# A change to a kernel

A Trainium2 kernel in raw Bass. Each change is traced through the code before it is run; then its result is given, and at the end why.

## The inputs

From the reference program:

~~~python
kernel_name = 'mk_macaron_d1_jaxref_r8_cd50b3'
~~~

The reference program's inputs, by name, type and shape:

~~~text
L0_attn_x: float32 [8, 512, 128]
L0_attn_time_mix_k: float32 [1, 1, 128]
L0_attn_time_mix_v: float32 [1, 1, 128]
L0_attn_time_mix_r: float32 [1, 1, 128]
L0_attn_time_decay: float32 [128]
L0_attn_time_first: float32 [128]
L0_attn_Wk: float32 [128, 128]
L0_attn_Wv: float32 [128, 128]
L0_attn_Wr: float32 [128, 128]
L0_attn_Wo: float32 [128, 128]
L0_ffn_gate_w: float32 [128, 8]
L0_ffn_w1: float32 [8, 128, 512]
L0_ffn_w3: float32 [8, 128, 512]
L0_ffn_w2: float32 [8, 512, 128]
~~~

## The kernel

This version passes the check below.

~~~python
from collections import Counter
from contextlib import ExitStack
import concourse.bass as bass
from concourse import mybir
ALU = mybir.AluOpType
ACT = mybir.ActivationFunctionType
AX = mybir.AxisListType
F32 = mybir.dt.float32
F16 = mybir.dt.float16
BF16 = mybir.dt.bfloat16
I32 = mybir.dt.int32
U8 = mybir.dt.uint8
P = 128
B, S, D = 8, 512, 128
E, F, TOPK = 8, 512, 2
FC = F // P
JU = S // P
UNITS = (3, 3, 2)
GROUPS = len(UNITS)
U0 = tuple(sum(UNITS[:g]) for g in range(GROUPS))
UG = max(UNITS)
JG = UG * JU
T = 256
TH = T // P
NT = tuple((u * S * TOPK + E * (T - 1)) // T for u in UNITS)
RUNS = 2 * GROUPS
START = tuple(sum(NT[q % GROUPS] for q in range(r)) for r in range(RUNS + 1))
TILES = START[RUNS]
HALVES = 2 * TILES
EPS = 1e-5
WS = 64.0
MAGIC = 0x5F3759DF
NEG = -1e30
BIG = 3e38
WRING = 4
XSLOTS = 3
SLOTS = 2
RING = 2 * SLOTS
LOOPED = 148
NORM = [("stats", 0), ("rsqrt", 1), ("norm", 2), ("hi", 3), ("lo", 4), ("turn", 4), ("xnT", 5), ("logits", 6),
        ("keep", 7)]
MIX = [("combine", 0), ("mstats", 1), ("mrsqrt", 2), ("mnorm", 3), ("hi_m", 4), ("lo_m", 5), ("turn_m", 6),
       ("xT", 7), ("pk", 8), ("k", 9), ("pv", 9), ("v", 10), ("pr", 10), ("peak", 10), ("gaps", 11), ("r", 11),
       ("exps", 12), ("exps2", 12), ("sum_a", 14), ("sum_b", 15), ("weigh", 16), ("total", 17), ("divide", 18),
       ("divide2", 19), ("att", 20), ("out", 21), ("add", 22)]
CHOOSE = [("pick", 0), ("pick2", 1), ("count", 2), ("place", 3), ("place2", 4), ("scatter", 5), ("tiles", 5), ("weights", 6)]
ATT = [step for step, _ in MIX].index("att") + 1
HOLDS = [("turn", "A", "xnT"), ("turn_m", "A", "xT"), ("pv", "A", "v"), ("out", "A", "add"), ("count", "A", "place2"),
         ("logits", "B", "keep"), ("pk", "B", "k"), ("pr", "B", "r"), ("count", "B", "place"),
         ("norm", "xn", "lo"), ("mnorm", "xn", "lo_m"), ("xnT", "xnT", "keep"), ("pick", "routing", "weights"),
         ("peak", "gaps", "exps2"), ("exps", "exps", "total"), ("sum_a", "sums", "att")]
COST = {"dve": {"combine": 1.5, "stats": 1.2, "mstats": 1.2, "rsqrt": 1.5, "mrsqrt": 1.5, "norm": 1.3, "mnorm": 1.3,
                "lo": 0.6, "lo_m": 0.6, "peak": 1.2, "gaps": 1.4, "sum_a": 1.2, "sum_b": 1.2, "weigh": 1.2,
                "total": 1.2, "divide": 1.5, "divide2": 1.7, "att": 1.5, "add": 0.6, "pick": 1.3, "pick2": 1.3,
                "place": 2.2, "place2": 1.2, "tiles": 0.8, "weights": 0.9},
        "act": {"hi": 0.5, "hi_m": 0.5, "xnT": 0.5, "keep": 0.2, "xT": 1.0, "k": 0.5, "v": 0.5, "r": 0.5,
                "exps": 1.7, "exps2": 1.7, "count": 2.6}}
ROOM = {"dve": 2.9, "act": 4}
def make_plan():
    chains = []
    def chain(steps, run, b, first, follows=()):
        chains.append((steps, run, b, first, list(follows), []))
        return chains[-1]
    def route(run, normed):
        chain(CHOOSE, run, 0, 0, normed)
    for run in range(1, GROUPS):
        route(run, [chain(NORM, run, b, 0) for b in range(UNITS[run])])
    for g in range(GROUPS):
        stored = 2 * START[g + 1] + 2
        mixed = [chain(MIX, g, b, stored + 3 + 4 * b) for b in range(UNITS[g])]
        route(GROUPS + g, [chain(NORM, GROUPS + g, b, 0, [mixed[b]]) for b in range(UNITS[g])])
    for g in range(GROUPS - 1):
        stored = 2 * START[GROUPS + g + 1] + 2
        for b in range(UNITS[g]):
            chain([("combine", 0), ("write", 3)], GROUPS + g, b, stored + 3 + 4 * b)
    first = range(UNITS[0])
    plan = [(-1, "stats", 0, b) for b in first] + [(-1, "rsqrt", 0, 0)]
    plan += [(-1, "norm", 0, b) for b in first]
    plan += [(-1, step, 0, b) for b in first for step in ("turn", "xnT", "logits", "keep")]
    plan += [(-1, "hi", 0, b) for b in first] + [(-1, "pick", 0, 0), (-1, "pick2", 0, 0), (-1, "count", 0, 0)]
    plan += [(-1, "lo", 0, b) for b in first]
    plan += [(-1, step, 0, 0) for step, _ in CHOOSE[3:]]
    held = {}
    for half in range(HALVES):
        load, wanted = Counter(), set()
        for g in range(RUNS - 1):
            if half == 2 * START[g + 1] + 2:
                plan += [(half, "gather", g, b) for b in range(UNITS[g % GROUPS])]
        for k, (steps, run, b, start, follows, done) in enumerate(chains):
            lane = [c for c in chains[:k] if c[0] is steps]
            while len(done) < len(steps):
                step, at = steps[len(done)]
                due = done[-1] + at - steps[len(done) - 1][1] if done else start
                takes = [what for name, what, _ in HOLDS if name == step]
                frees = [what for _, what, name in HOLDS if name == step]
                if (half < due or any(len(c[5]) <= len(done) for c in lane[-1:])
                        or any(len(c[5]) < len(c[0]) or c[5][-1] >= half for c in follows)):
                    break
                if wanted & set(takes):
                    break
                if any(held.get(what) is not None for what in takes if what not in frees):
                    wanted.update(takes)
                    break
                if (step == "xT" and any(c[5] and len(c[5]) < ATT for c in lane[:-1])
                        or step == "keep" and any(len(c[5]) < 2 or c[5][1] >= half for c in chains
                                                  if c[0] is CHOOSE and c[1] < run)
                        or any(load[eng] and load[eng] + COST[eng].get(step, 0) > ROOM[eng] for eng in COST
                               if step in COST[eng])):
                    break
                for what in frees:
                    held[what] = None
                for what in takes:
                    held[what] = k
                for eng in COST:
                    load[eng] += COST[eng].get(step, 0)
                done.append(half)
                plan.append((half, step, run, b))
    assert all(len(c[5]) == len(c[0]) for c in chains)
    last = [(HALVES, step, RUNS - 1, b) for step in ("gather", "combine", "write") for b in range(UNITS[-1])]
    return plan + last
PLAN = make_plan()
def count(steps, upto):
    order = [p[1:] for p in PLAN if p[1] in steps]
    return order.index(upto) + 1
def wait(eng, sem, value):
    if not isinstance(value, int) or value > 0:
        eng.wait_ge(sem, value)
def in_order(eng, half, step, halves, before_halves=None):
    for _, name, run, b in (p for p in PLAN if p[0] < 0):
        step(name, run, b)
    if before_halves:
        before_halves()
    for n in range(LOOPED):
        half(n, n % RING)
        for _, name, run, b in (p for p in PLAN if p[0] == n):
            step(name, run, b)
    at = LOOPED
    stops = sorted({-(-p[0] // RING) * RING for p in PLAN if LOOPED <= p[0] < HALVES} | {halves})
    for stop in stops:
        if stop > at:
            with eng.Fori(at // RING, stop // RING) as i:
                for k in range(RING):
                    half(i * RING + k, k)
            at = stop
        for _, name, run, b in (p for p in PLAN if LOOPED <= p[0] < HALVES and -(-p[0] // RING) * RING == stop):
            step(name, run, b)
def last_steps(step):
    for _, name, run, b in (p for p in PLAN if p[0] == HALVES):
        step(name, run, b)
def macaron_kernel(nc, x, channel_vecs, att_w, gate, w1, w3, w2, out):
    with ExitStack() as ctx:
        def sb(name, shape, dt=F32):
            return ctx.enter_context(nc.sbuf_tensor(name, shape, dt))
        def ps(name, shape, dt=F32):
            return ctx.enter_context(nc.psum_tensor(name, shape, dt))
        def sem(name):
            return ctx.enter_context(nc.semaphore(name))
        rows_in = [nc.dram_tensor(f"rows_in{g}", (NT[g] * T, 2 * D), F16, kind="Internal").ap() for g in range(GROUPS)]
        rows_out = [nc.dram_tensor(f"rows_out{g}", (NT[g] * T, D), F32, kind="Internal").ap() for g in range(GROUPS)]
        xres = sb("xres", [P, B * JU, D])
        up_w = sb("up_w", [P, E, 4, F], F16)
        down_w = sb("down_w", [P, E, FC, D])
        stage_w = sb("stage_w", [P, 2, WRING, F])
        gate_w = sb("gate_w", [P, E])
        att_raw = sb("att_raw", [P, 4, D])
        qkv_f = sb("qkv_f", [P, 6, D])
        qkv_w = sb("qkv_w", [P, 6, 2, D], F16)
        vecs = sb("vecs", [P, 5])
        omix = sb("omix", [P, 3])
        wdec = sb("wdec", [P, 2])
        wfull = sb("wfull", [P, S])
        ident = sb("ident", [P, P])
        ident16 = sb("ident16", [P, P], F16)
        upper = sb("upper", [P, P], BF16)
        ones16 = sb("ones16", [P, P], BF16)
        zrow = sb("zrow", [P, 2 * D], F16)
        e_desc = sb("e_desc", [P, JG, E])
        t_iota = sb("t_iota", [P, max(NT), E])
        stats = sb("stats", [P, JU, 6])
        mv = sb("mv", [P, B, JU, 2])
        var = sb("var", [P, B, JU])
        bits = sb("bits", [P, B, JU], I32)
        rstd = sb("rstd", [P, B, JU])
        nwt = sb("nwt", [P, B, JU])
        xn = sb("xn", [P, XSLOTS, JU, D])
        parts = sb("parts", [P, B * JU, 2 * D], F16)
        xnT = sb("xnT", [P, S])
        logit = sb("logit", [P, JG, E])
        rt = [sb(f"rt{i}", [P, JG, E]) for i in range(3)]
        pick = [sb(f"pick{i}", [P, JG, E]) for i in range(2)]
        mx = [sb(f"mx{i}", [P, JG]) for i in range(2)]
        kx = sb("kx", [P, JG])
        chosen = sb("chosen", [P, JG, E], BF16)
        cnt = sb("cnt", [P, E * JG])
        run_s = sb("run_s", [P, E * JG])
        one_s = sb("one_s", [P, E * JG])
        ne = sb("ne", [P, 6, E])
        nei = sb("nei", [P, E], I32)
        tcmp = sb("tcmp", [P, max(NT), E])
        teid = sb("teid", [P, TILES + 1])
        slotf = sb("slotf", [P, 2, JG])
        slot = sb("slot", [P, 2, B * JU], I32)
        wts = sb("wts", [P, 2, B * JU])
        ed = sb("ed", [P, 2, JG])
        eid = sb("eid", [P, TILES], I32)
        rin = sb("rin", [P, SLOTS, TH, 2 * D], F16)
        rT = sb("rT", [P, SLOTS, 2, T], F16)
        sil = sb("sil", [P, 2, FC // 2 * T])
        h = sb("h", [P, RING, FC // 2, T])
        yrow = sb("yrow", [P, SLOTS, TH, D])
        yg = sb("yg", [P, UG, TOPK, JU, D])
        xT = sb("xT", [P, 2, 2, S + 2], F16)
        kk = sb("kk", [P, 2, S])
        vv = sb("vv", [P, 2, S])
        tr = sb("tr", [P, 2, S])
        pp = sb("pp", [P, S + 1])
        dd = sb("dd", [P, S])
        mn = sb("mn", [P, 2, S])
        mxx = sb("mxx", [P, 2, S])
        e1 = sb("e1", [P, 2, S])
        e2 = sb("e2", [P, 2, S])
        kv = sb("kv", [P, S])
        aa = sb("aa", [P, S + 1])
        bb = sb("bb", [P, S + 1])
        num = sb("num", [P, S])
        den = sb("den", [P, S])
        tm = sb("tm", [P, S])
        att = sb("att", [P, S])
        pa = [ps(f"pa{q}", [P, FC // 2 * T]) for q in range(2)]
        pb = [ps(f"pb{q}", [P, FC // 2 * T]) for q in range(2)]
        pT = ps("pT", [P, 2, T], F16)
        py = ps("py", [P, TH, D])
        bkA = ps("bkA", [P, S])
        bkB = ps("bkB", [P, S])
        s_x = [sem(f"x_in{g}") for g in range(GROUPS)]
        s_small = sem("small_in")
        s_stage = [sem(f"stage_in{i}") for i in range(WRING)]
        s_w2 = sem("w2_in")
        s_zrow = sem("zrow_made")
        s_fill = [sem(f"rows_zeroed{g}") for g in range(GROUPS)]
        s_const = sem("const_made")
        s_uphi = sem("up_hi_made")
        s_uplo = sem("up_lo_made")
        s_qf = sem("qkv_folded")
        s_qhi = sem("qkv_hi_made")
        s_qlo = sem("qkv_lo_made")
        s_wexp = sem("decay_exp_made")
        s_chain = sem("dve_chain")
        s_xn = sem("xn_made")
        s_hi = sem("parts_hi_made")
        s_lo = sem("parts_lo_made")
        s_afull = sem("bankA_full")
        s_aread = sem("bankA_read")
        s_bfull = sem("bankB_full")
        s_bread = sem("bankB_read")
        s_chosen = sem("chosen_made")
        s_ed = sem("gap_exp_made")
        s_slots = sem("slots_made")
        s_eid = sem("tile_experts_made")
        s_scat = [sem(f"scattered{g}") for g in range(GROUPS)]
        s_rin = [sem(f"tile_in{i}") for i in range(SLOTS)]
        s_turn = sem("tile_turned")
        s_rT = sem("tile_copied")
        s_up = sem("up_done")
        s_sil = sem("silu_done")
        s_h = sem("h_made")
        s_y = sem("down_done")
        s_yrow = sem("y_copied")
        s_yst = [sem(f"y_stored{i}") for i in range(SLOTS)]
        s_gat = [sem(f"gathered{b}") for b in range(UG)]
        s_comb = sem("combined")
        s_min = sem("minmax_made")
        s_exp = sem("exps_made")
        s_sums = sem("sums_made")
        s_att = sem("att_made")
        s_out = sem("out_stored")
        block = ctx.enter_context(nc.Block())
        A_STEPS = ("turn", "turn_m", "pv", "out", "count")
        B_STEPS = ("logits", "pk", "pr", "count")
        NORMS = ("norm", "mnorm")
        SPLITS = {"norm": "hi", "mnorm": "hi_m"}
        def units(run, b):
            u = U0[run % GROUPS] + b
            return u, slice(u * JU, (u + 1) * JU)
        def tile_of(n, k):
            return (n - k) // 2 + k // 2, k // 2
        def xn_slot(name, run, b):
            return (count(NORMS, (name, run, b)) - 1) % XSLOTS
        @block.sync
        def _(sp):
            xv = x.rearrange("b (j p) d -> p (b j) d", p=P)
            ov = out.rearrange("b (j p) d -> p (b j) d", p=P)
            for u in range(UNITS[0]):
                sp.dma_start(xres[:, u * JU:(u + 1) * JU, :], xv[:, u * JU:(u + 1) * JU, :]).then_inc(s_x[0], 16)
            sp.dma_start(gate_w[:], gate).then_inc(s_small, 16)
            sp.dma_start(vecs[:], channel_vecs).then_inc(s_small, 16)
            sp.dma_start(att_raw[:], att_w).then_inc(s_small, 16)
            def fill(g):
                sp.dma_start(rows_in[g].rearrange("(p r) c -> p r c", p=P),
                             zrow[:, None, :].to_broadcast([P, NT[g] * TH, 2 * D])).then_inc(s_fill[g], 16)
            sp.wait_ge(s_zrow, 1)
            fill(0)
            def stage(k, e):
                for n, a in enumerate((w1, w3)):
                    sp.dma_start(stage_w[:, n, k, :], a[bass.ds(e, 1), :, :].rearrange("e d f -> d (e f)")
                                 ).then_inc(s_stage[k], 16)
            for k in range(WRING):
                stage(k, k)
            sp.dma_start(down_w[:], w2.rearrange("e (c p) d -> p e c d", p=P)).then_inc(s_w2, 16)
            for g in range(1, GROUPS):
                js = slice(U0[g] * JU, (U0[g] + UNITS[g]) * JU)
                sp.dma_start(xres[:, js, :], xv[:, js, :]).then_inc(s_x[g], 16)
                fill(g)
            for e in range(WRING, E):
                sp.wait_ge(s_uplo, e - WRING + 1)
                stage(e % WRING, e)
            def rows(tensors, t):
                run = max(r for r in range(RUNS) if START[r] <= t)
                i = t - START[run]
                return tensors[run % GROUPS][i * T:(i + 1) * T, :].rearrange("(h p) c -> p h c", p=P)
            def load(t):
                if t in START:
                    run = START.index(t)
                    sp.wait_ge(s_scat[run % GROUPS], 16 * TOPK * JU * UNITS[run % GROUPS] * (run // GROUPS + 1))
                wait(sp, s_turn, t - SLOTS + 1)
                sp.dma_start(rin[:, t % SLOTS, :, :], rows(rows_in, t)).then_inc(s_rin[t % SLOTS], 16)
            def store(t):
                sp.wait_ge(s_yrow, t + 1)
                sp.dma_start(rows(rows_out, t), yrow[:, t % SLOTS, :, :]).then_inc(s_yst[t % SLOTS], 16)
            def step(name, run, b):
                if name == "write":
                    u, js = units(run, b)
                    sp.wait_ge(s_comb, count(("combine",), ("combine", run, b)))
                    sp.dma_start(ov[:, js, :], xres[:, js, :]).then_inc(s_out, 16)
            for t in range(SLOTS):
                load(t)
            for t in range(TILES + 1):
                if t + SLOTS < TILES:
                    load(t + SLOTS)
                if t >= 1:
                    store(t - 1)
                for _, name, run, b in (p for p in PLAN if p[0] in (2 * t, 2 * t + 1)):
                    step(name, run, b)
            sp.wait_ge(s_out, 16 * B)
        @block.gpsimd
        def _(pool):
            pool.memset(ident[:], 0.0).then_inc(s_const, 1)
            pool.memset(upper[:], 0.0).then_inc(s_const, 1)
            pool.wait_ge(s_const, 2)
            pool.affine_select(out=ident[:], in_=ident[:], compare_op=ALU.not_equal, fill=1.0, base=0,
                               pattern=[[-1, P]], channel_multiplier=1).then_inc(s_const, 1)
            pool.affine_select(out=upper[:], in_=upper[:], compare_op=ALU.is_ge, fill=1.0, base=0,
                               pattern=[[-1, P]], channel_multiplier=1).then_inc(s_const, 1)
            pool.wait_ge(s_const, 4)
            pool.tensor_copy(ident16[:], ident[:]).then_inc(s_const, 1)
            pool.iota(e_desc[:], [[0, JG], [-1, E]], E, 0, allow_small_or_imprecise_dtypes=True).then_inc(s_const, 1)
            pool.iota(t_iota[:], [[1, max(NT)], [0, E]], 0, 0, allow_small_or_imprecise_dtypes=True).then_inc(s_const, 1)
            for _, name, run, b in PLAN:
                g = run % GROUPS
                if name == "scatter":
                    pool.wait_ge(s_slots, run + 1)
                    pool.wait_ge(s_lo, max(count(("lo", "lo_m"), ("lo", run, i)) for i in range(UNITS[g])))
                    if run < GROUPS:
                        pool.wait_ge(s_fill[g], 16)
                    for j in range(U0[g] * JU, (U0[g] + UNITS[g]) * JU):
                        for c in range(TOPK):
                            pool.indirect_dma_start(
                                rows_in[g][:], bass.IndirectOffsetOnAxis(ap=slot[:, c, j:j + 1], axis=0),
                                parts[:, j, :], None).then_inc(s_scat[g], 16)
                if name == "gather":
                    if b == 0:
                        for k in range(SLOTS):
                            pool.wait_ge(s_yst[k], 16 * len(range(k, START[run + 1], SLOTS)))
                    before = [p[1:] for p in PLAN if p[1] == "gather" and p[3] == b]
                    if before.index((name, run, b)):
                        _, last_run, _ = before[before.index((name, run, b)) - 1]
                        pool.wait_ge(s_comb, count(("combine",), ("combine", last_run, b)))
                    for j in range(JU):
                        for c in range(TOPK):
                            pool.indirect_dma_start(
                                yg[:, b, c, j, :], None, rows_out[g][:],
                                bass.IndirectOffsetOnAxis(ap=slot[:, c, (U0[g] + b) * JU + j:(U0[g] + b) * JU + j + 1], axis=0)
                            ).then_inc(s_gat[b], 16)
        @block.scalar
        def _(act):
            act.wait_ge(s_small, 16 * 3)
            act.activation(wdec[:, 0:1], vecs[:, 3:4], ACT.Exp).then_inc(s_wexp, 1)
            def split_weights():
                with act.Fori(0, E // WRING) as i:
                    for k in range(WRING):
                        act.wait_ge(s_stage[k], 32 * i + 32)
                        act.activation(up_w[:, bass.ds(i * WRING + k, 1), 0::2, :].rearrange("p e a f -> p (e a) f"),
                                       stage_w[:, :, k, :], ACT.Copy, scale=WS).then_inc(s_uphi, 1)
                act.wait_ge(s_qf, 1)
                act.activation(qkv_w[:, :, 0, :], qkv_f[:], ACT.Copy, scale=WS).then_inc(s_qhi, 1)
            def copy_T(t, slot, halves_done=0):
                act.wait_ge(s_turn, t + 1)
                wait(act, s_up, halves_done)
                act.activation(rT[:, slot, :, :], pT[:], ACT.Copy).then_inc(s_rT, 1)
            def copy_y(t, slot, rounds):
                act.wait_ge(s_y, 2 * t + 2)
                wait(act, s_yst[slot], 16 * rounds)
                act.activation(yrow[:, slot, :, :], py[:], ACT.Copy).then_inc(s_yrow, 1)
            def half(n, k):
                t, slot = tile_of(n, k)
                if k % 2 == 0 and not (isinstance(n, int) and n == HALVES - 2):
                    copy_T(t + 1, (slot + 1) % SLOTS, n)
                act.wait_ge(s_up, n + 1)
                act.activation(sil[:, k % 2, :], pa[k % 2][:], ACT.Silu, scale=1.0 / WS).then_inc(s_sil, 1)
                if k % 2 and not (isinstance(n, int) and n == 1):
                    copy_y(t - 1, (slot - 1) % SLOTS, (n - k - (RING if k == 1 else 0)) // RING)
            def step(name, run, b):
                u, js = units(run, b)
                me = (name, run, b)
                if name in ("hi", "hi_m"):
                    src = ("norm" if name == "hi" else "mnorm", run, b)
                    act.wait_ge(s_xn, count(NORMS, src))
                    act.activation(parts[:, js, 0:D], xn[:, xn_slot(*src), :, :], ACT.Copy).then_inc(s_hi, 1)
                if name == "xnT":
                    act.wait_ge(s_afull, count(A_STEPS, ("turn", run, b)))
                    wait(act, s_bfull, count(("xnT",), me) and last_logits(run, b))
                    act.activation(xnT[:], bkA[:], ACT.Copy).then_inc(s_aread, 1)
                if name == "keep":
                    act.wait_ge(s_bfull, count(B_STEPS, ("logits", run, b)))
                    wait(act, s_chosen, run)
                    act.activation(logit[:, b * JU:(b + 1) * JU, :],
                                   bkB[:, 0:JU * E].rearrange("p (j e) -> p j e", e=E), ACT.Copy).then_inc(s_bread, 1)
                if name == "count":
                    act.wait_ge(s_chosen, run + 1)
                    jg = JU * UNITS[run % GROUPS]
                    act.activation(ed[:, 0, 0:jg], ed[:, 1, 0:jg], ACT.Exp).then_inc(s_ed, 1)
                if name == "xT":
                    act.wait_ge(s_afull, count(A_STEPS, ("turn_m", run, b)))
                    act.activation(xT[:, u % 2, :, 2:S + 2], bkA[:].bitcast(F16).rearrange("p (h s) -> p h s", h=2),
                                   ACT.Copy).then_inc(s_aread, 1)
                if name == "k":
                    act.wait_ge(s_bfull, count(B_STEPS, ("pk", run, b)))
                    wait(act, s_att, count(("att",), ("att", run, b)) - 2)
                    act.activation(kk[:, u % 2, :], bkB[:], ACT.Copy, scale=1.0 / WS).then_inc(s_bread, 1)
                if name == "v":
                    act.wait_ge(s_afull, count(A_STEPS, ("pv", run, b)))
                    act.activation(vv[:, u % 2, :], bkA[:], ACT.Copy, scale=0.5 / WS).then_inc(s_aread, 1)
                if name == "r":
                    act.wait_ge(s_bfull, count(B_STEPS, ("pr", run, b)))
                    act.activation(tr[:, u % 2, :], bkB[:], ACT.Tanh, scale=0.5 / WS).then_inc(s_bread, 1)
                if name == "exps":
                    act.wait_ge(s_min, count(("gaps",), ("gaps", run, b)))
                    wait(act, s_sums, count(("total",), ("total", run, b)) - 1)
                    act.activation(e1[:], mn[:], ACT.Exp)
                if name == "exps2":
                    act.activation(e2[:], mxx[:], ACT.Exp, scale=-1.0).then_inc(s_exp, 1)
            def last_logits(run, b):
                i = count(("logits",), ("logits", run, b))
                order = [p[1:] for p in PLAN if p[1] == "logits"]
                return count(B_STEPS, order[i - 2]) if i >= 2 else 0
            in_order(act, half, step, before_halves=lambda: (split_weights(), copy_T(0, 0)), halves=HALVES - RING)
            for n in range(HALVES - RING, HALVES):
                half(n, n % RING)
            copy_y(TILES - 1, (TILES - 1) % SLOTS, (TILES - 1) // SLOTS)
        @block.vector
        def _(dve):
            chained = [0]
            def link(ins):
                chained[0] += 1
                ins.then_inc(s_chain, 1)
                dve.wait_ge(s_chain, chained[0])
            dve.memset(zrow[:], 0.0).then_inc(s_zrow, 1)
            dve.memset(ones16[:], 1.0)
            dve.memset(one_s[:], 1.0)
            dve.memset(pp[:, 0:1], NEG)
            dve.memset(aa[:, 0:1], 0.0)
            dve.memset(bb[:, 0:1], 0.0)
            dve.memset(wfull[:], 0.0)
            dve.memset(teid[:], 0.0)
            link(dve.memset(xT[:, :, :, 0:2], 0.0))
            def statistics(run, b):
                u, js = units(run, b)
                for j in range(JU):
                    ins = dve.bn_stats(stats[:, j, :], xres[:, js, :][:, j, :])
                link(ins)
                for j in range(JU):
                    ins = dve.bn_aggr(mv[:, u, j, :], stats[:, j, :])
                link(ins)
            def rsqrt(bs):
                v, r, w = var[:, bs, :], rstd[:, bs, :], nwt[:, bs, :]
                link(dve.tensor_scalar(v, mv[:, bs, :, 1], EPS, None, ALU.add))
                link(dve.tensor_scalar(bits[:, bs, :], v.bitcast(I32), 1, None, ALU.logical_shift_right))
                link(dve.tensor_scalar(r.bitcast(I32), bits[:, bs, :], -1.0, float(MAGIC), ALU.mult, ALU.add))
                for _ in range(3):
                    link(dve.tensor_tensor(w, r, r, ALU.mult))
                    link(dve.scalar_tensor_tensor(w, w, -0.5, v, ALU.mult, ALU.mult))
                    link(dve.scalar_tensor_tensor(r, w, 1.5, r, ALU.add, ALU.mult))
            def normalise(name, run, b):
                u, js = units(run, b)
                i, at = count(NORMS, (name, run, b)), xn_slot(name, run, b)
                if i > XSLOTS:
                    order = [p[1:] for p in PLAN if p[1] in NORMS]
                    old, orun, ob = order[i - XSLOTS - 1]
                    dve.wait_ge(s_hi, count(("hi", "hi_m"), (SPLITS[old], orun, ob)))
                    if old == "norm":
                        dve.wait_ge(s_afull, count(A_STEPS, ("turn", orun, ob)))
                for j in range(JU):
                    ins = dve.tensor_scalar(xn[:, at, j, :], xres[:, js, :][:, j, :], mv[:, u, j, 0:1], rstd[:, u, j:j + 1],
                                            ALU.subtract, ALU.mult)
                ins.then_inc(s_xn, 1)
            def parts_lo(name, run, b):
                u, js = units(run, b)
                src = ("norm" if name == "lo" else "mnorm", run, b)
                dve.wait_ge(s_xn, count(NORMS, src))
                dve.wait_ge(s_hi, count(("hi", "hi_m"), (SPLITS[src[0]], run, b)))
                dve.tensor_tensor(parts[:, js, D:2 * D], xn[:, xn_slot(*src), :, :], parts[:, js, 0:D],
                                  ALU.subtract).then_inc(s_lo, 1)
            def pick_expert(run, c):
                g = run % GROUPS
                jg = JU * UNITS[g]
                lg, masked, first, picked = logit[:, 0:jg, :], rt[0][:, 0:jg, :], rt[1][:, 0:jg, :], pick[c][:, 0:jg, :]
                def per_token(v):
                    return v[:, 0:jg, None].to_broadcast([P, jg, E])
                if c == 0:
                    dve.wait_ge(s_const, 7)
                    dve.wait_ge(s_bread, max(count(B_STEPS, ("logits", run, b)) for b in range(UNITS[g])))
                src = masked if c else lg
                link(dve.tensor_reduce(mx[c][:, 0:jg], src, AX.X, ALU.max))
                link(dve.tensor_tensor(first, src, per_token(mx[c]), ALU.is_equal))
                link(dve.tensor_tensor(first, first, e_desc[:, 0:jg, :], ALU.mult))
                link(dve.tensor_reduce(kx[:, 0:jg], first, AX.X, ALU.max))
                link(dve.tensor_tensor(picked, e_desc[:, 0:jg, :], per_token(kx), ALU.is_equal))
                if c == 0:
                    link(dve.scalar_tensor_tensor(masked, picked, -BIG, lg, ALU.mult, ALU.add))
                else:
                    wait(dve, s_ed, run)
                    dve.tensor_tensor(ed[:, 1, 0:jg], mx[1][:, 0:jg], mx[0][:, 0:jg], ALU.subtract)
                    dve.tensor_tensor(chosen[:, 0:jg, :], pick[0][:, 0:jg, :], pick[1][:, 0:jg, :],
                                      ALU.add).then_inc(s_chosen, 1)
            def place(run):
                g = run % GROUPS
                jg = JU * UNITS[g]
                cnt_f, run_f = cnt[:, 0:E * jg], run_s[:, 0:E * jg]
                cnt_e, run_e = (v.rearrange("p (e j) -> p e j", e=E) for v in (cnt_f, run_f))
                dve.wait_ge(s_bfull, count(B_STEPS, ("count", run, 0)))
                dve.tensor_copy(cnt_e, bkB[:, 0:jg * E].rearrange("p (j e) -> p e j", e=E)).then_inc(s_bread, 1)
                dve.wait_ge(s_bread, count(B_STEPS, ("count", run, 0)))
                link(dve.tensor_tensor_scan(run_f, one_s[:, 0:E * jg], cnt_f, 0.0, ALU.mult, ALU.add))
                link(dve.tensor_reduce(ne[:, 0, :], cnt_e, AX.X, ALU.add))
                link(dve.tensor_scalar(nei[:], ne[:, 0, :], float(T - 1), None, ALU.add))
                link(dve.tensor_scalar(nei[:], nei[:], T.bit_length() - 1, None, ALU.logical_shift_right))
                link(dve.tensor_copy(ne[:, 1, :], nei[:]))
                link(dve.tensor_tensor_scan(ne[:, 2, :], one_s[:, 0:E], ne[:, 1, :], 0.0, ALU.mult, ALU.add))
                link(dve.tensor_tensor(ne[:, 3, :], ne[:, 2, :], ne[:, 1, :], ALU.subtract))
                link(dve.tensor_tensor(ne[:, 4, :], run_e[:, :, jg - 1], ne[:, 0, :], ALU.subtract))
                link(dve.scalar_tensor_tensor(ne[:, 5, :], ne[:, 3, :], float(T), ne[:, 4, :], ALU.mult, ALU.subtract))
                link(dve.tensor_tensor(run_f, run_f, cnt_f, ALU.subtract))
                link(dve.tensor_tensor(run_e, run_e, ne[:, 5, :, None].to_broadcast([P, E, jg]), ALU.add))
            def place2(run):
                g = run % GROUPS
                jg = JU * UNITS[g]
                js = slice(U0[g] * JU, U0[g] * JU + jg)
                run_e = run_s[:, 0:E * jg].rearrange("p (e j) -> p e j", e=E)
                dve.wait_ge(s_afull, count(A_STEPS, ("count", run, 0)))
                dve.tensor_tensor(rt[0][:, 0:jg, :], bkA[:, 0:jg * E].rearrange("p (j e) -> p j e", e=E),
                                  run_e.rearrange("p e j -> p j e"), ALU.add).then_inc(s_aread, 1)
                dve.wait_ge(s_aread, count(A_STEPS, ("count", run, 0)))
                for c in range(TOPK):
                    link(dve.tensor_tensor(rt[1 + c][:, 0:jg, :], rt[0][:, 0:jg, :], pick[c][:, 0:jg, :], ALU.mult))
                for c in range(TOPK):
                    link(dve.tensor_reduce(slotf[:, c, 0:jg], rt[1 + c][:, 0:jg, :], AX.X, ALU.add))
                dve.tensor_copy(slot[:, :, js], slotf[:, :, 0:jg]).then_inc(s_slots, 1)
            def tiles(run):
                g, n0 = run % GROUPS, START[run]
                nt = NT[g]
                link(dve.tensor_tensor(tcmp[:, 0:nt, :], t_iota[:, 0:nt, :],
                                       ne[:, 2, None, :].to_broadcast([P, nt, E]), ALU.is_ge))
                te = teid[:, n0 + 1:n0 + nt + 1]
                link(dve.tensor_reduce(te, tcmp[:, 0:nt, :], AX.X, ALU.add))
                link(dve.tensor_scalar(te, te, float(E - 1), None, ALU.min))
                dve.scalar_tensor_tensor(eid[:, n0:n0 + nt], teid[:, n0:n0 + nt], float(E), te, ALU.mult,
                                         ALU.add).then_inc(s_eid, 1)
            def expert_weights(run):
                g = run % GROUPS
                jg = JU * UNITS[g]
                js = slice(U0[g] * JU, U0[g] * JU + jg)
                dve.wait_ge(s_ed, run + 1)
                link(dve.tensor_scalar(mx[0][:, 0:jg], ed[:, 0, 0:jg], 2.0, 2.0, ALU.mult, ALU.add))
                link(dve.reciprocal(mx[1][:, 0:jg], mx[0][:, 0:jg]))
                link(dve.tensor_scalar(wts[:, 0, js], mx[1][:, 0:jg], 1.0 / WS, None, ALU.mult))
                dve.tensor_tensor(wts[:, 1, js], wts[:, 0, js], ed[:, 0, 0:jg], ALU.mult)
            def weights():
                dve.wait_ge(s_small, 16 * 3)
                dve.wait_ge(s_wexp, 1)
                dve.tensor_scalar(omix[:], vecs[:, 0:3], -1.0, 1.0, ALU.mult, ALU.add)
                link(dve.tensor_scalar(wdec[:, 0:1], wdec[:, 0:1], -1.0, None, ALU.mult))
                dve.tensor_tensor(wdec[:, 1:2], wdec[:, 0:1], vecs[:, 4:5], ALU.add)
                dve.tensor_scalar(wfull[:], wfull[:], wdec[:, 0:1], None, ALU.add)
                for i in range(3):
                    dve.tensor_scalar(qkv_f[:, i, :], att_raw[:, i, :], vecs[:, i:i + 1], None, ALU.mult)
                    ins = dve.tensor_scalar(qkv_f[:, 3 + i, :], att_raw[:, i, :], omix[:, i:i + 1], None, ALU.mult)
                ins.then_inc(s_qf, 1)
                with dve.Fori(0, E // WRING) as i:
                    for k in range(WRING):
                        e = i * WRING + k
                        dve.wait_ge(s_uphi, e + 1)
                        dve.scalar_tensor_tensor(
                            up_w[:, bass.ds(e, 1), 1::2, :].rearrange("p e a f -> p (e a) f"), stage_w[:, :, k, :], WS,
                            up_w[:, bass.ds(e, 1), 0::2, :].rearrange("p e a f -> p (e a) f"),
                            ALU.mult, ALU.subtract).then_inc(s_uplo, 1)
                dve.wait_ge(s_qf, 1)
                dve.wait_ge(s_qhi, 1)
                dve.scalar_tensor_tensor(qkv_w[:, :, 1, :], qkv_f[:], WS, qkv_w[:, :, 0, :],
                                         ALU.mult, ALU.subtract).then_inc(s_qlo, 1)
            def half(n, k):
                dve.wait_ge(s_sil, n + 1)
                wait(dve, s_y, n - RING + 1)
                dve.tensor_tensor(h[:, k, :, :].rearrange("p c t -> p (c t)"), sil[:, k % 2, :], pb[k % 2][:],
                                  ALU.mult).then_inc(s_h, 1)
            def combine(run, b):
                g, (u, js) = run % GROUPS, units(run, b)
                runs = [p[2] for p in PLAN if p[1] == "gather" and p[3] == b]
                dve.wait_ge(s_gat[b], 16 * TOPK * JU * (runs.index(run) + 1))
                for c in range(TOPK):
                    for j in range(JU):
                        xj = xres[:, js, :][:, j, :]
                        ins = dve.scalar_tensor_tensor(xj, yg[:, b, c, j, :], wts[:, c, u * JU + j:u * JU + j + 1],
                                                       xj, ALU.mult, ALU.add)
                    if c == 0:
                        link(ins)
                ins.then_inc(s_comb, 1)
                dve.wait_ge(s_comb, count(("combine",), ("combine", run, b)))
            def step(name, run, b):
                u, _ = units(run, b)
                k, v, r = kk[:, u % 2, :], vv[:, u % 2, :], tr[:, u % 2, :]
                if name == "combine":
                    combine(run, b)
                if name in ("stats", "mstats"):
                    if name == "stats" and run < GROUPS:
                        dve.wait_ge(s_x[run], 16 * (UNITS[0] if run == 0 else 1))
                    statistics(run, b)
                if name in ("rsqrt", "mrsqrt"):
                    rsqrt(slice(u, u + 1) if name == "mrsqrt" or run else slice(0, UNITS[0]))
                if name in NORMS:
                    normalise(name, run, b)
                if name in ("lo", "lo_m"):
                    parts_lo(name, run, b)
                if name == "pick":
                    pick_expert(run, 0)
                if name == "pick2":
                    pick_expert(run, 1)
                if name == "place":
                    place(run)
                if name == "place2":
                    place2(run)
                if name == "tiles":
                    tiles(run)
                if name == "weights":
                    expert_weights(run)
                if name == "peak":
                    dve.wait_ge(s_bread, count(B_STEPS, ("pk", run, b)))
                    link(dve.tensor_tensor_scan(pp[:, 1:], wfull[:], k, NEG, ALU.add, ALU.max))
                    link(dve.scalar_tensor_tensor(dd[:], pp[:, 0:S], vecs[:, 4:5], k, ALU.subtract, ALU.subtract))
                if name == "gaps":
                    wait(dve, s_exp, count(("exps2",), ("exps2", run, b)) - 1)
                    dve.tensor_scalar(mn[:, 0, :], dd[:], 0.0, None, ALU.min)
                    dve.tensor_scalar(mxx[:, 0, :], dd[:], 0.0, None, ALU.max)
                    dve.tensor_scalar(mn[:, 1, :], dd[:], wdec[:, 1:2], 0.0, ALU.add, ALU.min)
                    dve.tensor_scalar(mxx[:, 1, :], dd[:], wdec[:, 1:2], 0.0, ALU.add, ALU.max).then_inc(s_min, 1)
                if name == "sum_a":
                    dve.wait_ge(s_exp, count(("exps2",), ("exps2", run, b)))
                    dve.wait_ge(s_aread, count(A_STEPS, ("pv", run, b)))
                    link(dve.tensor_tensor(kv[:], e2[:, 1, :], v, ALU.mult))
                    link(dve.tensor_tensor_scan(aa[:, 1:], e1[:, 1, :], kv[:], 0.0, ALU.mult, ALU.add))
                if name == "sum_b":
                    link(dve.tensor_tensor_scan(bb[:, 1:], e1[:, 1, :], e2[:, 1, :], 0.0, ALU.mult, ALU.add))
                    dve.tensor_tensor(num[:], e1[:, 0, :], aa[:, 0:S], ALU.mult)
                if name == "weigh":
                    dve.tensor_tensor(tm[:], e2[:, 0, :], v, ALU.mult)
                    link(dve.tensor_tensor(den[:], e1[:, 0, :], bb[:, 0:S], ALU.mult))
                if name == "total":
                    dve.tensor_tensor(num[:], num[:], tm[:], ALU.add)
                    dve.tensor_tensor(den[:], den[:], e2[:, 0, :], ALU.add).then_inc(s_sums, 1)
                    dve.wait_ge(s_sums, count(("total",), ("total", run, b)))
                if name == "divide":
                    dve.wait_ge(s_bread, count(B_STEPS, ("pr", run, b)))
                    dve.scalar_tensor_tensor(num[:], r, 1.0, num[:], ALU.add, ALU.mult)
                    link(dve.reciprocal(tm[:, 0:S // 4], den[:, 0:S // 4]))
                if name == "divide2":
                    link(dve.reciprocal(tm[:, S // 4:3 * S // 4], den[:, S // 4:3 * S // 4]))
                if name == "att":
                    link(dve.reciprocal(tm[:, 3 * S // 4:], den[:, 3 * S // 4:]))
                    dve.tensor_tensor(att[:], num[:], tm[:], ALU.mult).then_inc(s_att, 1)
                if name == "add":
                    u, js = units(run, b)
                    at = count(A_STEPS, ("out", run, b))
                    dve.wait_ge(s_afull, at)
                    dve.tensor_tensor(xres[:, js, :], xres[:, js, :], bkA[:].rearrange("p (j d) -> p j d", d=D),
                                      ALU.add).then_inc(s_aread, 1)
                    dve.wait_ge(s_aread, at)
            in_order(dve, half, step, before_halves=weights, halves=HALVES)
            last_steps(step)
        @block.tensor
        def _(pe):
            pe.wait_ge(s_const, 7)
            up_bytes = up_w[:].rearrange("p e a f -> p (e a f)").bitcast(U8)
            down_bytes = down_w[:].rearrange("p e c d -> p (e c d)").bitcast(U8)
            def turn_tile(t, slot):
                loads = t // SLOTS + 1 if isinstance(t, int) else (t - slot) // SLOTS + 1
                pe.wait_ge(s_rin[slot], 16 * loads)
                wait(pe, s_rT, t)
                for part in range(2):
                    for hh in range(TH):
                        mm = pe.transpose(pT[:, part, hh * P:(hh + 1) * P],
                                          rin[:, slot, hh, part * D:(part + 1) * D], ident16[:])
                mm.then_inc(s_turn, 1)
            def up_chunk(k, c, e):
                for bank, w in ((pa[k % 2], 0), (pb[k % 2], 2)):
                    for i, (wp, xp) in enumerate(((0, 0), (0, 1), (1, 0))):
                        at = 2 * ((w + wp) * F + (k % 2 * (FC // 2) + c) * P)
                        mm = pe.matmul(bank[:, c * T:(c + 1) * T],
                                       up_bytes[:, bass.ds(e * (2 * 4 * F) + at, 2 * P)].bitcast(F16),
                                       rT[:, k // 2, xp, :], start=(i == 0), stop=(i == 2))
                return mm
            def down(n, k, e):
                pe.wait_ge(s_h, n + 1)
                if k % 2 == 0:
                    wait(pe, s_yrow, tile_of(n, k)[0])
                for c in range(FC // 2):
                    at = 4 * (k % 2 * (FC // 2) + c) * D
                    w = down_bytes[:, bass.ds(e * (4 * FC * D) + at, 4 * D)].bitcast(F32)
                    for hh in range(TH):
                        mm = pe.matmul(py[:, hh, :], h[:, k, c, hh * P:(hh + 1) * P], w,
                                       start=(k % 2 == 0 and c == 0 and hh == 0),
                                       stop=(k % 2 == 1 and c == FC // 2 - 1), skip_group_check=True)
                mm.then_inc(s_y, 1)
            experts = [None] * SLOTS
            def load_expert(t, slot):
                both = pe.value_load(eid[0:1, bass.ds(t, 1)], min_val=0, max_val=E * E - 1)
                experts[slot] = pe.snap(both % E, min_val=0, max_val=E - 1)
                return both
            def half(n, k):
                t, slot = tile_of(n, k)
                looped = not isinstance(n, int)
                if not looped and k % 2 == 0 and t in START:
                    pe.wait_ge(s_eid, START.index(t) + 1)
                if k % 2 == 0 and not (looped and k == 2):
                    both = load_expert(t, slot)
                    if looped or n == HALVES - RING:
                        experts[-1] = pe.snap(both // E, min_val=0, max_val=E - 1)
                if k % 2 == 0:
                    pe.wait_ge(s_rT, t + 1)
                wait(pe, s_h, n - 1)
                up_chunk(k, 0, experts[slot])
                if k % 2 == 0 and not (isinstance(n, int) and n == HALVES - 2):
                    turn_tile(t + 1, (slot + 1) % SLOTS)
                up_chunk(k, 1, experts[slot]).then_inc(s_up, 1)
                if looped and k == 1:
                    nxt = pe.value_load(eid[0:1, bass.ds(t + 1, 1)], min_val=0, max_val=E * E - 1)
                if not (isinstance(n, int) and n < 2):
                    down(n - 2, (k - 2) % RING, experts[slot - 1])
                if looped and k == 1:
                    experts[1] = pe.snap(nxt % E, min_val=0, max_val=E - 1)
            def bank_free(s_read, uses):
                wait(pe, s_read, uses - 1)
            def project(u, i, bank):
                n = 0
                for f, start in ((i, 2), (3 + i, 1)):
                    for wp, xp in ((0, 0), (0, 1), (1, 0)):
                        mm = pe.matmul(bank[:], qkv_w[:, f, wp, :], xT[:, u % 2, xp, start:start + S],
                                       start=(n == 0), stop=(n == 5))
                        n += 1
                return mm
            def step(name, run, b):
                u, js = units(run, b)
                me = (name, run, b)
                if name in A_STEPS:
                    bank_free(s_aread, count(A_STEPS, me))
                if name in B_STEPS:
                    bank_free(s_bread, count(B_STEPS, me))
                if name == "turn":
                    pe.wait_ge(s_xn, count(NORMS, ("norm", run, b)))
                    for j in range(JU):
                        mm = pe.transpose(bkA[:, j * P:(j + 1) * P], xn[:, xn_slot("norm", run, b), j, :], ident[:])
                    mm.then_inc(s_afull, 1)
                if name == "logits":
                    pe.wait_ge(s_small, 16 * 3)
                    pe.wait_ge(s_aread, count(A_STEPS, ("turn", run, b)))
                    for j in range(JU):
                        mm = pe.matmul(bkB[:, j * E:(j + 1) * E], xnT[:, j * P:(j + 1) * P], gate_w[:],
                                       start=True, stop=True)
                    mm.then_inc(s_bfull, 1)
                if name == "count":
                    pe.wait_ge(s_chosen, run + 1)
                    cols = UNITS[run % GROUPS] * JU * E
                    cv = chosen[:].rearrange("p j e -> p (j e)")[:, 0:cols]
                    pe.matmul(bkB[:, 0:cols], ones16[:], cv, start=True, stop=True).then_inc(s_bfull, 1)
                    pe.matmul(bkA[:, 0:cols], upper[:], cv, start=True, stop=True).then_inc(s_afull, 1)
                if name == "turn_m":
                    pe.wait_ge(s_lo, count(("lo", "lo_m"), ("lo_m", run, b)))
                    a16 = bkA[:].bitcast(F16)
                    for part in range(2):
                        for j in range(JU):
                            mm = pe.transpose(a16[:, part * S + j * P:part * S + (j + 1) * P],
                                              parts[:, u * JU + j, part * D:(part + 1) * D], ident16[:])
                    mm.then_inc(s_afull, 1)
                if name == "pk":
                    pe.wait_ge(s_qlo, 1)
                    pe.wait_ge(s_aread, count(A_STEPS, ("turn_m", run, b)))
                    project(u, 0, bkB).then_inc(s_bfull, 1)
                if name == "pv":
                    project(u, 1, bkA).then_inc(s_afull, 1)
                if name == "pr":
                    project(u, 2, bkB).then_inc(s_bfull, 1)
                if name == "out":
                    pe.wait_ge(s_att, count(("att",), ("att", run, b)))
                    for j in range(JU):
                        mm = pe.matmul(bkA[:, j * P:(j + 1) * P], att[:, j * P:(j + 1) * P], att_raw[:, 3, :],
                                       start=True, stop=True)
                    mm.then_inc(s_afull, 1)
            def weights_in():
                turn_tile(0, 0)
                pe.wait_ge(s_uplo, E)
                pe.wait_ge(s_w2, 16)
            in_order(pe, half, step, before_halves=weights_in, halves=HALVES - RING)
            for n in range(HALVES - RING, HALVES):
                half(n, n % RING)
            for n in range(HALVES - 2, HALVES):
                down(n, n % RING, experts[(TILES - 1) % SLOTS])
def kernel(L0_attn_x, L0_attn_time_mix_k, L0_attn_time_mix_v, L0_attn_time_mix_r, L0_attn_time_decay,
           L0_attn_time_first, L0_attn_Wk, L0_attn_Wv, L0_attn_Wr, L0_attn_Wo, L0_ffn_gate_w, L0_ffn_w1,
           L0_ffn_w3, L0_ffn_w2):
    import numpy as np
    import concourse.bacc as bacc
    from concourse.bass_utils import run_bass_kernel_spmd
    vec = [L0_attn_time_mix_k, L0_attn_time_mix_v, L0_attn_time_mix_r, L0_attn_time_decay, L0_attn_time_first]
    arrays = {
        "x": np.ascontiguousarray(L0_attn_x),
        "channel_vecs": np.ascontiguousarray(np.stack([np.asarray(v).reshape(D) for v in vec], axis=1)),
        "att_w": np.ascontiguousarray(np.stack(
            [np.asarray(w).T for w in (L0_attn_Wk, L0_attn_Wv, L0_attn_Wr, L0_attn_Wo)], axis=1)),
        "gate": np.ascontiguousarray(L0_ffn_gate_w),
        "w1": np.ascontiguousarray(L0_ffn_w1),
        "w3": np.ascontiguousarray(L0_ffn_w3),
        "w2": np.ascontiguousarray(L0_ffn_w2),
    }
    nc = bacc.Bacc("TRN2", target_bir_lowering=False, num_devices=1)
    args = [nc.dram_tensor(f"in_{n}", a.shape, mybir.dt.from_np(a.dtype), kind="ExternalInput").ap()
            for n, a in arrays.items()]
    out = nc.dram_tensor("out_0", (B, S, D), F32, kind="ExternalOutput").ap()
    macaron_kernel(nc, *args, out)
    r = run_bass_kernel_spmd(nc, [{f"in_{n}": a for n, a in arrays.items()}], core_ids=[0])
    return r.results[0]["out_0"]
~~~

## The check

Each version is built for the chip and then run in the instruction-level simulator with its race detector on. The run must end, and the outputs must be finite and agree with the reference within bounds. A version can fail by a data race, a semaphore race, a deadlock, NaN or inf, wrong values, a read of memory that it has not written, or a refusal by the build. The simulator fills memory that was never written with NaN and refuses most reads of bytes that still belong to an earlier tile.

## Change 1, to the kernel above

~~~diff
--- before.py
+++ after.py
@@ -54,7 +54,7 @@
                 "total": 1.2, "divide": 1.5, "divide2": 1.7, "att": 1.5, "add": 0.6, "pick": 1.3, "pick2": 1.3,
                 "place": 2.2, "place2": 1.2, "tiles": 0.8, "weights": 0.9},
         "act": {"hi": 0.5, "hi_m": 0.5, "xnT": 0.5, "keep": 0.2, "xT": 1.0, "k": 0.5, "v": 0.5, "r": 0.5,
-                "exps": 1.7, "exps2": 1.7, "count": 2.6}}
+                "exps": 1.7, "exps2": 4.5, "count": 2.6}}
 ROOM = {"dve": 2.9, "act": 4}
 def make_plan():
     chains = []
~~~

### Trace

1. The diff has one hunk. `COST["act"]["exps2"]` goes from 1.7 to 4.5, while `ROOM["act"]` stays 4. No instruction, buffer, bank or semaphore changes. Only the half at which `make_plan` puts steps can move, and with it every count that `count()` derives from PLAN.

2. Can a step dearer than the room ever be placed? The test is `load[eng] and load[eng] + COST[eng].get(step, 0) > ROOM[eng]`. With load 0 it is false, so `exps2` goes into a half whose ACT load is still 0. It never shares a half with its `exps` (1.7 + 4.5 > 4). After it, every ACT step of that half is refused.

3. Sizes. NT = 5112//256 = 19, 19, and 4088//256 = 15. START = 0, 19, 38, 53, 72, 91, 106, so HALVES is 212. Mix chains start at 43, 47, 51, then 81, 85, 89, then 111, 115. Runs 3, 4 and 5 begin at halves 106, 144 and 182. Routing must be scheduled before these, or PE waits for `s_eid` or a load that its own stall prevents.

4. Group 0 by hand. b0: xT 50, k and pv 52, v, pr and peak 53, gaps and r 54, exps 55. exps2 finds 1.7 and goes to 56. b1's `k` is refused at 56 and lands at 57; v and peak 58, gaps 59. Its exps needs the `exps` hold, freed by b0's total at 61, so exps is 61 and exps2 62. b0: sum_a 58, att 64, out 65, add 66.

5. Can the holds lock? b2 takes A with turn_m at 58, after b1's v frees it, and keeps it until xT, which needs b0's att. b0's pv is long done and its att at 64 needs no A; xT follows in half 64, and b0's out takes A at 65. b2 then has peak 67, gaps 68, exps 69, exps2 70, sum_a 72, att 78, add 80. The hold cycle does not form.

6. b2's norm chain runs about 81 to 88, then pick 89, count 92, place2 94, scatter and tiles 95. PE first needs tile 53 at half 104, in `turn_tile(t + 1, ...)`. About ten halves are spare. Older chains are visited first, so group 1 cannot starve them.

7. Group 1 is the same pattern 38 halves later: add near 118 and scatter near 132, plus a half or two where it meets run 3's `count`; the need is at 142. Group 2 has two units. Run 4's norms put small ACT loads in some halves near 122 to 129, which can push an exps2 by one or two halves. Its last add falls near 140 to 146 and scatter near 155 to 165, against 180. `assert all(len(c[5]) == len(c[0]) ...)` holds.

8. More work may now fall at or after LOOPED = 148. Is that legal? `in_order` rounds each half up to a multiple of 4, and all engines emit those steps in PLAN order, so waits inside one stop point backwards. The looped PE half skips `s_eid`, but tile 91 is read around half 181 after `wait(pe, s_h, n - 1)` of earlier halves, and DVE emitted `tiles` before those halves. The writes of runs 3 and 4 sit at least 3 halves after combine, so even a combine rounded up by 3 is reached without the later loads. That closes the loop region.

9. Is anything unprotected between exps and exps2 once other ACT work separates them? `exps` has no increment; `sum_a` waits on `s_exp` of the later exps2. The Trainium skill calls the ScalarE queue strict FIFO, and exps still precedes exps2. e1 and e2 are freed by the `s_sums` wait of exps, ahead of both. mn and mxx are rewritten only after `wait(dve, s_exp, ... - 1)`. dd is guarded because the `gaps` hold runs from peak to exps2 and the next peak's first `link` comes before its write of dd.

10. Could delay reuse kk, vv, tr or xT by parity too early? `k` waits `s_att` at count - 2, v and r follow it on ACT, and xT is held until the older chain's att is planned. On the banks, `bank_free` uses counts recomputed from the new PLAN, so each A and B use still waits for the preceding read.

11. Weighing: the likeliest failure would be a late route, and the margins are about 10, 10 and 14 halves. The riskiest separated access is e1's write, closed by `dve.wait_ge(s_exp, count(("exps2",), ...))`. The arithmetic is unchanged. The forecast is a pass, with residual doubt in the hand schedule of groups 1 and 2.

Verdict before the run: it passes the check (chance of passing: 90 in 100).

### Result

The version deadlocked.

~~~text
DeadlockException: Deadlock detected!
simulate(): machine quiescent with 5 timeline(s) still parked — deadlock:
  Core 0: SP waits for PL, PL waits for SP.
  The program has branches, so an instruction said to be still to come may never run.
  Core 0: SP is stuck at I-370 (EventSemaphore, just before kernel.py:326): scattered1 (Sem133) is 384 and must be >= 768. PL I-1104 (DMACopy, kernel.py:367) would add 16, but comes 51 instructions after I-1025, where PL is stuck; 23 more instructions would add to it.
  Core 0: PL is stuck at I-1025 (EventSemaphore, just before kernel.py:380): y_stored0 (Sem144) is 560 and must be >= 576. SP I-377 (DMACopy, kernel.py:329) would add 16, but comes 4 instructions after I-370, where SP is stuck; 17 more instructions would add to it.
  Core 0: ACT is stuck at I-2350 (EventSemaphore, just before kernel.py:399): tile_turned (Sem137) is 72 and must be >= 73. PE I-13043 (Matmult, kernel.py:709) would add 1, but comes 4 instructions after I-13039, where PE is stuck; 25 more instructions would add to it.
  Core 0: PE is stuck at I-13039 (EventSemaphore, just before kernel.py:709): tile_in0 (Sem135) is 576 and must be >= 592. SP I-371 (DMACopy, kernel.py:326) would add 16, but comes 1 instruction after I-370, where SP is stuck; 16 more instructions would add to it.
  Core 0: DVE is stuck at I-4916 (EventSemaphore, just before kernel.py:613): silu_done (Sem140) is 142 and must be >= 143. ACT I-2353 (Activation, kernel.py:409) would add 1, but comes 3 instructions after I-2350, where ACT is stuck; 53 more instructions would add to it.
~~~

## Why change 1 failed

Another version passed the same check. Against the failing version:

~~~diff
--- before.py
+++ after.py
@@ -54,8 +54,8 @@
                 "total": 1.2, "divide": 1.5, "divide2": 1.7, "att": 1.5, "add": 0.6, "pick": 1.3, "pick2": 1.3,
                 "place": 2.2, "place2": 1.2, "tiles": 0.8, "weights": 0.9},
         "act": {"hi": 0.5, "hi_m": 0.5, "xnT": 0.5, "keep": 0.2, "xT": 1.0, "k": 0.5, "v": 0.5, "r": 0.5,
-                "exps": 1.7, "exps2": 4.5, "count": 2.6}}
-ROOM = {"dve": 2.9, "act": 4}
+                "exps": 1.7, "exps2": 1.7, "count": 2.6}}
+ROOM = {"dve": 2.95, "act": 4}
 def make_plan():
     chains = []
     def chain(steps, run, b, first, follows=()):
~~~

The rule comes from the code: `scatter` of run 4 must come before `gather` of run 3 in PLAN. Pool issues both in PLAN order, and SP issues `load(72)` before `store(70)`.

START is 0, 19, 38, 53, 72, 91, 106. SP is in `load(72)`, waiting for `s_scat[1]` at 16·2·4·3·2 = 768. It has 384, so run 1 has scattered and run 4 has not. Pool waits for `y_stored0` at 576 = 16·36, the even tiles below `START[4]` = 72. That is run 3's gather, put at half 2·72 + 2 = 146. It has 560, so tile 70 is missing. Its store follows `load(72)` on SP, and the 24 missing scatters follow the gather on Pool.

The dearer `exps2` delays the mixing chains and so run 4's routing. As gathers are appended first in a half, the scatter was planned at half 146 or later. PE lacks tile 72 (592 = 16·37) in half 142; ACT and DVE follow.

In the hunk, `"exps2": 1.7` moves the routing forward again and is a cure. ROOM 2.95 is not needed, since the first kernel passes with 2.9. A chip would hang too (not run): the code makes the waits circular, and the Trainium skill's page on debugging hangs lists unsatisfiable semaphore waits as a cause.

The trace in hindsight. Step 7 went wrong: "Group 1 is the same pattern 38 halves later: add near 118 and scatter near 132 ... the need is at 142". The need was right. The date was copied from group 0 and not run through `make_plan`; the message puts the scatter at 146 or later.

Step 6's "Older chains are visited first, so group 1 cannot starve them" is false as a rule. A younger chain may take A with `turn_m` and keep it until `xT`, which waits for the `att` of earlier units, while an older norm chain's `turn` or a `count` needs A. The exact plan is not recomputed here.

No step compared `scatter` of run r + 1 with `gather` of run r on Pool. The code shows that order, and PLAN is plain arithmetic, so the cycle could be found before the run. Step 8's "waits inside one stop point backwards" looks at PLAN order alone. The `s_yst` wait of a gather reaches, through SP's `load(72)`, a scatter that may stand later in PLAN. Step 11's margin of about 10 halves for run 4 was false too, since it rests on step 7's date.

To carry over. When a cost in a greedy planner changes, compute the dates of every run, not the first one shifted, and check each run's `scatter` against the previous run's `gather` and the half that first needs its tile.
